# A change to a kernel

A Trainium2 kernel in raw Bass. Each change is traced through the code before it is run; then its result is given, and at the end why.

## The inputs

From the reference program:

~~~python
kernel_name = 'mk_lm_tower_d1_tok_ids512_r4_9d927a'
~~~

The reference program's inputs, by name, type and shape:

~~~text
x: int32 [2, 2048]
L0_tok_weight: float32 [64, 128]
L0_tok_end_ids: int32 [2]
L0_attn_Wq: float32 [8, 16]
L0_attn_Wk: float32 [8, 16]
L0_attn_Wv: float32 [8, 16, 16]
L0_attn_Wm: float32 [128, 128]
L0_ffn_ln_g: float32 [128]
L0_ffn_ln_b: float32 [128]
L0_ffn_w_r: float32 [8, 128]
L0_ffn_b_r: float32 [8]
L0_ffn_W1: float32 [8, 128, 512]
L0_ffn_b1: float32 [8, 512]
L0_ffn_W2: float32 [8, 512, 128]
L0_ffn_b2: float32 [8, 128]
~~~

## The kernel

This version passes the check below. Parts that the changes do not touch are left out, as marked.

~~~python
from contextlib import ExitStack
import numpy as np
import concourse.bass as bass
from concourse import mybir
F32 = mybir.dt.float32
F32R = mybir.dt.float32r
BF16 = mybir.dt.bfloat16
I32 = mybir.dt.int32
ALU = mybir.AluOpType
ACT = mybir.ActivationFunctionType
AX = mybir.AxisListType
P = 128
B, T, D = 2, 2048, 128
SYM = 64
STATES = 3
CLS = STATES * SYM
ROWS = B * CLS
NT = ROWS // P
H, HD = 8, 16
HA = HD + 1
VB = 2 * HA
LOW = 32
KR = LOW + B * H
Q_HI, Q_LO = 2 * LOW, 3 * LOW
E, DH = 8, 512
FT = DH // P
J = T // P
EPS = 1e-5
HALF = 64
PAIRS = H // 2
# ... lines 31 to 35 left out
def build(nc, x, weight, end_ids, columns, wv, wm, b_r, w1, ffn_columns, w2, out):
    ctx = ExitStack()
    with ctx:
        def sb(name, shape, dt=F32):
            return ctx.enter_context(nc.sbuf_tensor(name, shape, dt))
        def sem(name):
            return ctx.enter_context(nc.semaphore(name))
        ps = ctx.enter_context(nc.psum_tensor("ps", [P, 8, BANK], F32))
        x_i = sb("x_i", [P, B, J], I32)
        ends_i = sb("ends_i", [P, 2], I32)
        emb = sb("emb", [SYM, D])
# ... lines 47 to 59 left out
        ident = sb("ident", [P, P])
        pick = sb("pick", [P, E], F32R)
        head_of_row = sb("head_of_row", [P, H])
        batch_of_row = sb("batch_of_row", [P, B])
        half_of_row = sb("half_of_row", [P, 2])
        iota_part = sb("iota_part", [P, 1])
        iota_row = sb("iota_row", [P, SYM], BF16)
        iota_code = sb("iota_code", [P, STATES])
        hot_id = sb("hot_id", [P, HT])
        head_mask = sb("head_mask", [P, H])
        batch_sel = sb("batch_sel", [B * STATES, 8, B, H], BF16)
        own_batch = sb("own_batch", [B * STATES, B])
        state_absent = sb("state_absent", [B * STATES, STATES])
        before = sb("before", [P, E, E])
        neg_half = sb("neg_half", [P, NT])
# ... lines 75 to 81 stand in the diff
        no_end = sb("no_end", [P, B, J])
        local = sb("local", [P, B, J])
        final = sb("final", [P, B, J])
        state = sb("state", [P, B, J])
        cls = sb("cls", [P, B, J])
        hot_code = sb("hot_code", [P, J, B, STATES], BF16)
# ... lines 88 to 90 left out
        carry = sb("carry", [P, B])
        count_row = sb("count_row", [B * STATES, 2, SYM])
        is_absent = sb("is_absent", [B * STATES, SYM])
        penalty = sb("penalty", [B * STATES, STATES, SYM], BF16)
        cls_row = sb("cls_row", [B * J, P], BF16)
        cls_dram = nc.dram_tensor("cls_dram", [1, B * J * P], BF16).ap()
        hot = sb("hot", [P, HT, J, P], F32R)
        end_hot = sb("end_hot", [SYM, 4])
        gather = sb("gather", [SYM, 4, SYM])
        stats = sb("stats", [P, NT, 6])
        mv = sb("mv", [P, NT, 2])
        var = sb("var", [P, 2, NT])
        rstd = sb("rstd", [P, 2, NT])
        xn = sb("xn", [P, 2, D])
        xn_t = sb("xn_t", [P, 2 * P])
        xn_twice = sb("xn_twice", [P, STATES, 2, SYM])
        h0 = sb("h0", [P, NT, D])
        u_h0 = sb("u_h0", [P, NT, D])
        kq_cols = sb("kq_cols", [P, 4, LOW])
        keys_hl = sb("keys_hl", [P, STATES, SYM], F32R)
        key_side = sb("key_side", [P, STATES, H, SYM], F32R)
        query_side = sb("query_side", [P, ROWS], F32R)
        count = sb("count", [P, B * STATES])
        v_rows = sb("v_rows", [P, STATES * D])
        count_half = sb("count_half", [P, B * STATES, 2])
        v_cnt = sb("v_cnt", [P, STATES, PAIRS, P])
        base_scale = sb("base_scale", [P, NT])
# ... lines 118 to 127 stand in the diff
        rden = sb("rden", [P, NT, PAIRS, 2])
        heads = sb("heads", [P, NT, PAIRS, 2, HD])
        heads_t = sb("heads_t", [P, NT, P])
        h1 = sb("h1", [P, NT, D])
        stats3 = sb("stats3", [P, NT, 6])
# ... lines 133 to 141 left out
        tie = xn[:].rearrange("p k d -> p (k d)")[:, 0:NT * E * E].rearrange("p (t o e) -> p t o e", t=NT, o=E)
# ... lines 143 to 160 left out
        x_in = sem("x_in")
        end_in = sem("end_in")
        emb_in = sem("emb_in")
# ... lines 164 to 172 left out
        iota_ready = sem("iota_ready")
# ... lines 174 to 176 left out
        gather_ready = sem("gather_ready")
        h0_done = sem("h0_done")
        h0_ready = sem("h0_ready")
        var_ready = sem("var_ready")
        rstd_ready = sem("rstd_ready")
        var3_ready = sem("var3_ready")
        rstd3_ready = sem("rstd3_ready")
        xn_ready = sem("xn_ready")
        xf_ready = sem("xf_ready")
        xnt_done = sem("xnt_done")
        xnt_ready = sem("xnt_ready")
        twice_ready = sem("twice_ready")
        kq_zero = sem("kq_zero")
        kq_ready = sem("kq_ready")
        row_masks = sem("row_masks")
        query_zero = sem("query_zero")
        batch_rows = sem("batch_rows")
# ... lines 194 to 200 stand in the diff
        direct_done = sem("direct_done")
        closest_ready = sem("closest_ready")
        turned_done = sem("turned_done")
        square_ready = sem("square_ready")
        near_ready = sem("near_ready")
# ... lines 206 to 210 left out
        total_ready = sem("total_ready")
        total_done = sem("total_done")
        carry_ready = sem("carry_ready")
        carry_done = sem("carry_done")
        hot_ready = sem("hot_ready")
        countrow_done = sem("countrow_done")
        countrow_ready = sem("countrow_ready")
        penalty_ready = sem("penalty_ready")
        keyrow_done = sem("keyrow_done")
        key_split = sem("key_split")
        count_done = sem("count_done")
        cls_ready = sem("cls_ready")
        clsrow_done = sem("clsrow_done")
        clsrow_ready = sem("clsrow_ready")
# ... lines 225 to 263 left out
        mixed_done = sem("mixed_done")
        table_ready = sem("table_ready")
        y_done = sem("y_done")
        y_hi = sem("y_hi")
# ... lines 268 to 274 stand in the diff
        O_BANKS = (7, 6)
        CHAIN_BANKS = (3, 0, 3)
        ROUTE_BANKS = (4, 5, 4)
        TILE_COLS = (slice(0, P), slice(P, 2 * P), slice(HALF, HALF + P))
        HOT_RUN = J // 2
        HOT_STEPS = HT * J // HOT_RUN
        Y_GROUPS = B * J // 2
# ... lines 282 to 285 left out
        def tile(i):
            return slice(i * P, (i + 1) * P)
        def att_bank(i):
            return CHAIN_BANKS[i]
        def direct_bank(n):
            return ps[:, DIRECT_BANKS[n % 2], 0:CLS * 2]
        def turned_bank(n):
            return ps[:, TURNED_BANKS[n % 3], 0:ROWS]
        block = ctx.enter_context(nc.Block())
        @block.sync
        def _(sp):
            sp.dma_start(x_i[:], x.rearrange("b (p j) -> p b j", p=P)).then_inc(x_in, 16)
            sp.dma_start(emb[:], weight).then_inc(emb_in, 16)
# ... lines 299 to 305 left out
            sp.wait_ge(clsrow_ready, 1)
            sp.dma_start(cls_dram.rearrange("o (k p) -> (o k) p", p=P), cls_row[:]).then_inc(clsdram_out, 16)
            sp.wait_ge(clsdram_out, 16)
            sp.dma_start(cls_all[:].rearrange("p k t -> p (k t)"),
                         cls_dram.to_broadcast([P, B * J * P])).then_inc(clsall_in, 16)
            for n, (g, size) in enumerate(OUTPUTS):
                b, j = g * 2 // J, g * 2 % J
                sp.wait_ge(y_ready, g + size)
                sp.dma_start(out[b].rearrange("(p j) d -> p j d", j=J)[:, j:j + 2 * size, :],
                             y[:, b, j:j + 2 * size, :]).then_inc(y_out, 16)
            sp.wait_ge(y_out, 16 * len(OUTPUTS))
        @block.gpsimd
        def _(pool):
            n = 0
            def step(ins):
                nonlocal n
                n += 1
                ins.then_inc(pool_step, 1)
            def settle():
                pool.wait_ge(pool_step, n)
            G = nc.gpsimd
            step(G.memset(ident[:], 0.0))
            G.memset(pick[:].bitcast(F32), 0.0).then_inc(pick_zero, 1)
            G.memset(kq_cols[:], 0.0).then_inc(kq_zero, 1)
            G.memset(query_side[:].bitcast(F32), 0.0).then_inc(query_zero, 1)
            step(G.memset(head_mask[:], 1.0))
            settle()
            G.affine_select(out=ident[:], in_=ident[:], compare_op=ALU.not_equal, fill=1.0,
# ... lines 334 to 336 left out
            G.iota(iota_row[:], pattern=[[1, SYM]], base=0, channel_multiplier=0,
                   allow_small_or_imprecise_dtypes=True).then_inc(iota_ready, 1)
            step(G.affine_select(out=head_mask[:], in_=head_mask[:], compare_op=ALU.is_ge, fill=0.0,
                                 base=0, pattern=[[-HD, H]], channel_multiplier=1))
            settle()
            G.affine_select(out=head_mask[:], in_=head_mask[:], compare_op=ALU.is_ge, fill=0.0,
                            base=HD - 1, pattern=[[HD, H]], channel_multiplier=-1).then_inc(mask_ready, 1)
            G.iota(iota_code[:], pattern=[[1, STATES]], base=0, channel_multiplier=0,
                   allow_small_or_imprecise_dtypes=True).then_inc(iota_ready, 1)
# ... lines 346 to 353 left out
            settle()
            step(G.affine_select(out=batch_sel[:, 0:3, 0], in_=batch_sel[:, 0:3, 0], compare_op=ALU.is_ge, fill=0.0,
                                 base=STATES - 1, pattern=[[0, 3], [0, H]], channel_multiplier=-1))
            step(G.affine_select(out=batch_sel[:, 0:3, 1], in_=batch_sel[:, 0:3, 1], compare_op=ALU.is_ge, fill=0.0,
                                 base=-STATES, pattern=[[0, 3], [0, H]], channel_multiplier=1))
# ... lines 359 to 362 left out
            for b in range(B):
# ... lines 364 to 366 left out
                settle()
# ... lines 368 to 370 left out
            settle()
            G.memset(keys_hl[Q_HI:Q_HI + H].bitcast(F32), -1.0).then_inc(key_zero, 1)
            G.memset(keys_hl[Q_LO:Q_LO + H].bitcast(F32), -1.0).then_inc(key_zero, 1)
# ... lines 374 to 376 left out
            G.tensor_tensor(rstd[:, 1, 0:2], var[:, 1, 0:2], neg_half[:, 0:2], ALU.pow).then_inc(rstd_ready, 1)
            def low_w1(e):
                pool.wait_ge(w1_hi_ready, e + 1)
                G.tensor_tensor(w1_lo[:, e], w1_f[:, e], w1_hi[:, e].bitcast(F32), ALU.subtract).then_inc(w1_lo_ready, 1)
# ... lines 381 to 386 left out
            G.tensor_tensor(rstd[:, 0], var[:, 0], neg_half[:], ALU.pow).then_inc(rstd_ready, 1)
            def weigh_counts():
                pool.wait_ge(values_copied, 2)
                pool.wait_ge(row_masks, 2)
                step(G.tensor_tensor(count_half[:], count[:].unsqueeze(2)
                                     .to_broadcast([P, B * STATES, 2]), half_of_row[:].unsqueeze(1)
                                     .to_broadcast([P, B * STATES, 2]), ALU.mult))
                settle()
                pool.wait_ge(value_zero, 1)
                for b in range(B):
                    G.tensor_copy(v_cnt[:, :, :, b * VB:(b + 1) * VB].rearrange("p s k (m e) -> p s k m e", m=2)[..., HD],
                                  count_half[:, b * STATES:(b + 1) * STATES].unsqueeze(2)
                                  .to_broadcast([P, STATES, PAIRS, 2])).then_inc(v_ready, 1)
            def weigh_values(b):
                heads_of = [P, PAIRS, 2, HD]
                for st in range(STATES):
                    G.tensor_tensor(v_cnt[:, st, :, b * VB:(b + 1) * VB].rearrange("p k (m e) -> p k m e", m=2)[..., 0:HD],
                                    v_rows[:, st * D:(st + 1) * D].rearrange("p (k m e) -> p k m e", k=PAIRS, m=2),
                                    count_half[:, b * STATES + st].unsqueeze(1).unsqueeze(3).to_broadcast(heads_of),
                                    ALU.mult).then_inc(v_ready, 1)
# ... lines 407 to 415 left out
            def sum_up(e):
# ... lines 417 to 421 left out
                G.tensor_tensor(acc[:], acc[:], term[:, e % 2], ALU.add).then_inc(acc_ready, 1)
            for e in range(E - 2):
                sum_up(e)
        @block.scalar
        def _(act):
            act.dma_start(ends_i[:], end_ids.to_broadcast([P, 2])).then_inc(end_in, 16)
            act.dma_start(cols[:], columns).then_inc(cols_in, 16)
            for dst, src in ((wm_sb[:], wm), (br_row[:], b_r.to_broadcast([P, E])), (ffn_cols[:], ffn_columns)):
                act.dma_start(dst, src).then_inc(small_in, 16)
            act.wait_ge(ident_ready, 2)
            nc.scalar.activation(warm[:], iota_part[:], ACT.Exp, scale=-1.0)
            act.wait_ge(query_zero, 1)
# ... lines 434 to 441 stand in the diff
            for n, (a, z) in enumerate(((0, 2), (2, 3))):
                act.wait_ge(h0_done, n + 1)
                nc.scalar.activation(h0[:, a:z], ps[:, BK_H0, a * D:z * D].rearrange("p (t d) -> p t d", d=D),
                                     ACT.Copy).then_inc(h0_ready, 1)
            def high_w1(e):
                act.wait_ge(w1_in[e // 2], 16)
                nc.scalar.activation(w1_hi[:, e], w1_f[:, e], ACT.Copy).then_inc(w1_hi_ready, 1)
            def squares(n):
                k, st = n // STATES, n % STATES
                act.wait_ge(turned_done, n + 1)
                nc.scalar.activation(prob[:, k, st], turned_bank(n), ACT.Square, scale=0.5).then_inc(square_ready, 1)
            def spread_near(i):
                act.wait_ge(closest_ready, PAIRS * (i + 1))
                nc.scalar.activation(near[:, i], closest[:, i].unsqueeze(2).to_broadcast([P, H, SYM]), ACT.Square,
# ... lines 456 to 460 left out
            def turn_heads(i):
                act.wait_ge(headst_done, i + 1)
                nc.scalar.activation(heads_t[:, i], ps[:, att_bank(i), 2 * P:3 * P], ACT.Copy).then_inc(headst_ready, 1)
            def take_residual(i):
                act.wait_ge(att_done, i + 1)
                nc.scalar.activation(h1[:, i], ps[:, att_bank(i), 3 * P:4 * P], ACT.Copy).then_inc(h1_ready, 1)
            def take_rows(i):
# ... lines 468 to 488 stand in the diff
                                     scale=head_of_row[:, h:h + 1]).then_inc(last_side, 1)
            spread_keys(H - 2)
            spread_keys(H - 1)
            act.wait_ge(cols_in, 16)
            squares(0)
            squares(1)
            act.wait_ge(count_done, 1)
# ... lines 496 to 504 stand in the diff
            for n in range(9, 12):
                squares(n)
                exps(0, n - 9)
            exps(0, 3)
# ... lines 509 to 528 left out
            def take_gates(e):
# ... lines 530 to 532 left out
                nc.scalar.activation(gate_bc[:, e % 2], ps[:, 6, 0:ROWS], ACT.Copy).then_inc(gateb_ready, 1)
            for e in range(E):
                for f in range(FT):
# ... lines 536 to 541 left out
                    if e == 2 and f == 0:
                        act.wait_ge(baset_done, 1)
                        nc.scalar.activation(acc[:], ps[:, 6, 0:ROWS], ACT.Copy).then_inc(baset_ready, 1)
# ... lines 545 to 548 left out
            for g in range(Y_GROUPS):
                act.wait_ge(y_done, g + 1)
                nc.scalar.activation(y[:, g * 2 // J, g * 2 % J:g * 2 % J + 2],
                                     ps[:, (g + NT) % 8, :].rearrange("p (j k d) -> p j k d", j=2, k=2)[:, :, 0],
                                     ACT.Copy).then_inc(y_hi, 1)
        @block.vector
        def _(dve):
            n = 0
            def step(ins):
                nonlocal n
                n += 1
                ins.then_inc(dve_step, 1)
# ... lines 561 to 602 stand in the diff
            step(V.tensor_scalar(total_none[:], total_row[:], 0.0, None, ALU.is_equal))
# ... lines 604 to 639 stand in the diff
            V.tensor_scalar(kq_cols[:, 0:2, 0:B * H].rearrange("p g (b h) -> p g b h", b=B),
                            head_mask[:].unsqueeze(1).unsqueeze(1).to_broadcast([P, 2, B, H]), wk_col, None,
# ... lines 642 to 647 stand in the diff
            dve.wait_ge(xnt_done, 1)
            V.tensor_copy(xn_t[:], ps[:, BK_XNT, 0:2 * P]).then_inc(xnt_ready, 1)
            V.scalar_tensor_tensor(out=cls[:], in0=state[:], scalar=float(SYM), in1=x_f[:], op0=ALU.mult,
                                   op1=ALU.add).then_inc(cls_ready, 1)
            dve.wait_ge(h0_ready, 2)
            step(V.bn_stats(stats[:, 2], h0[:, 2]))
            settle()
            step(V.bn_aggr(mv[:, 2], stats[:, 2]))
            settle()
            V.tensor_scalar(var[:, 0], mv[:, :, 1], EPS, None, ALU.add).then_inc(var_ready, 1)
            dve.wait_ge(select_ready, 1)
            dve.wait_ge(countrow_done, 1)
            counts = [B * STATES, 2, SYM]
            V.tensor_scalar(count_row[:], ps[0:B * STATES, BK_CNT, 128:128 + SYM].unsqueeze(1).to_broadcast(counts),
                            own_batch[:, 0:1], None, ALU.mult).then_inc(countrow_ready, 1)
            dve.wait_ge(countrow_ready, 1)
            V.scalar_tensor_tensor(out=count_row[:], in0=ps[0:B * STATES, BK_CNT, 128 + SYM:128 + 2 * SYM].unsqueeze(1)
                                   .to_broadcast(counts), scalar=own_batch[:, 1:2], in1=count_row[:], op0=ALU.mult,
                                   op1=ALU.add).then_inc(countrow_ready, 1)
            dve.wait_ge(countrow_ready, 2)
            step(V.tensor_scalar(is_absent[:], count_row[:, 0], 0.0, None, ALU.is_equal))
            settle()
# ... lines 670 to 685 stand in the diff
            V.tensor_copy(keys_hl[0:KR], key_rows[0:KR]).then_inc(key_split, 1)
            dve.wait_ge(key_split, 1)
# ... lines 688 to 699 stand in the diff
                                head_of_row[:, 2 * k:2 * k + 2].unsqueeze(1).unsqueeze(3).to_broadcast(pair),
                                ALU.mult).then_inc(side_ready, 1)
            def closest_keys(i, k):
                n = i * PAIRS + k
                dve.wait_ge(direct_done, n + 1)
                V.tensor_reduce(closest[:, i, 2 * k:2 * k + 2],
                                direct_bank(n).rearrange("p (s m c) -> p m s c", s=STATES, m=2), AX.XY, ALU.min,
                                apply_absolute_value=True).then_inc(closest_ready, 1)
            def shift(i, k):
# ... lines 709 to 711 left out
                V.tensor_tensor(p, p, ps[:, NEAR_BANKS[i], k * P:(k + 1) * P].unsqueeze(1).to_broadcast([P, STATES, P]),
                                ALU.subtract).then_inc(shift_ready, 1)
            def class_ids():
                for t, a, z, own, first in ((0, 0, P, 1, 0), (1, 0, HALF, 1, P), (1, HALF, P, 0, -1), (2, 0, HALF, 0, -1),
                                            (2, HALF, P, 1, -HALF), (3, 0, P, 1, HALF)):
                    step(V.tensor_scalar(hot_id[a:z, t:t + 1], iota_part[a:z], float(own), float(first), ALU.mult,
                                         ALU.add))
            def normalise_heads(i):
# ... lines 720 to 725 left out
                settle()
                for a, z, b in rows:
                    V.tensor_tensor(heads[a:z, i], o[a:z, b, :, :, 0:HD], rden[a:z, i].unsqueeze(3)
                                    .to_broadcast([z - a, PAIRS, 2, HD]), ALU.mult).then_inc(heads_ready, 1)
            def residual(i):
# ... lines 731 to 733 left out
                V.tensor_scalar(var3[:, i, 1:2], mv3[:, i, 1:2], 1.0 + EPS, EPS * EPS, ALU.mult, ALU.add).then_inc(var3_ready, 1)
                V.tensor_scalar(var3[:, i, 0:1], mv3[:, i, 1:2], EPS, None, ALU.add).then_inc(var3_ready, 1)
            def double_norm(i):
                dve.wait_ge(rstd3_ready, 2 * i + 1)
                V.tensor_scalar(hn[:, i], h1[:, i], mv3[:, i, 0:1], rstd3[:, i, 1:2], ALU.subtract, ALU.mult).then_inc(hn_ready, 1)
            def split_rows(i):
                c = slice(i * P, (i + 1) * P)
# ... lines 741 to 743 left out
                V.tensor_tensor(hn_lo[:, c], hn_t[:, c], hn_hi[:, c].bitcast(F32), ALU.subtract).then_inc(hn_split, 1)
            def read_logits(i):
                dve.wait_ge(logit_done, i + 1)
                V.tensor_tensor(logit[:, i], ps[:, ROUTE_BANKS[i], P:P + E], br_row[:], ALU.add).then_inc(logit_read, 1)
            def base_rows(i):
                dve.wait_ge(rstd3_ready, 2 * i + 2)
                step(V.tensor_scalar(w_ln[:, i], h1[:, i], mv3[:, i, 0:1], rstd3[:, i, 0:1], ALU.subtract, ALU.mult))
# ... lines 751 to 760 stand in the diff
                shift(0, k)
                closest_keys(2, k)
            for k in range(PAIRS):
                shift(1, k)
# ... lines 765 to 785 left out
            step(V.tensor_reduce(top[:, :, 0], logit[:], AX.X, ALU.max))
            settle()
            V.tensor_tensor(shifted[:], logit[:], top[:].to_broadcast([P, NT, E]), ALU.subtract).then_inc(shifted_ready, 1)
            pairs = [P, NT, E, E]
            other = logit[:].unsqueeze(2).to_broadcast(pairs)
            own = logit[:].unsqueeze(3).to_broadcast(pairs)
            step(V.tensor_tensor(tie, other, own, ALU.is_equal))
            step(V.tensor_tensor(above[:], other, own, ALU.is_gt))
            settle()
            step(V.tensor_tensor(tie, tie, before[:].unsqueeze(1).to_broadcast(pairs), ALU.mult))
            settle()
            step(V.tensor_tensor(above[:], above[:], tie, ALU.add))
            settle()
            step(V.tensor_reduce(rank[:], above[:], AX.X, ALU.add))
            settle()
            dve.wait_ge(gexp_ready, 1)
            step(V.scalar_tensor_tensor(out=chosen[:], in0=rank[:], scalar=2.0, in1=e_exp[:], op0=ALU.is_lt,
                                        op1=ALU.mult))
            settle()
            step(V.tensor_reduce(gsum[:, :, 0], chosen[:], AX.X, ALU.add))
            settle()
            step(V.reciprocal(grec[:], gsum[:]))
            settle()
            dve.wait_ge(gate_zero, 1)
            twice = [P, NT, 2, E]
            V.tensor_tensor(gate[:, :, 0:2 * LOW].rearrange("p t (g e) -> p t g e", e=LOW)[:, :, :, 0:E], chosen[:].unsqueeze(2).to_broadcast(twice),
                            grec[:].unsqueeze(3).to_broadcast(twice), ALU.mult).then_inc(gate_ready, 1)
            def weigh(e, rows=slice(0, ROWS)):
# ... lines 814 to 817 left out
                V.scalar_tensor_tensor(out=term[:, e % 2, rows], in0=ps[:, 4 + e % 2, rows],
                                       scalar=b2_col[:, e:e + 1], in1=gate_bc[:, e % 2, rows],
                                       op0=ALU.add, op1=ALU.mult).then_inc(term_ready, 1)
            def one_hot(g):
                t, j = g // (J // HOT_RUN), g % (J // HOT_RUN) * HOT_RUN
                dve.wait_ge(clsall_in, 16)
                k = t // 2 * J + j
                V.tensor_scalar(hot[:, t, j:j + HOT_RUN], cls_all[:, k:k + HOT_RUN],
                                hot_id[:, t:t + 1], None, ALU.is_equal).then_inc(hot_out, 1)
            base_rows(2)
            dve.wait_ge(pick_zero, 1)
            V.tensor_copy(pick[0:LOW], ident[0:LOW, 0:E]).then_inc(pick_ready, 1)
            V.tensor_copy(pick[LOW:GR], ident[LOW:GR, LOW:GR]).then_inc(pick_ready, 1)
# ... lines 831 to 833 left out
            V.tensor_tensor(gates_hl[LOW:GR], ps[LOW:GR, 6, 0:ROWS], gates_hl[LOW:GR].bitcast(F32),
                            ALU.subtract).then_inc(gate_split, 1)
            class_ids()
            settle()
# ... lines 838 to 843 left out
            first, last = slice(0, 2 * P), slice(2 * P, ROWS)
            weigh(E - 1, first)
            weigh(E - 1, last)
            for n, (a, z) in enumerate(((0, 2), (2, 3))):
# ... lines 848 to 850 left out
                V.tensor_tensor(tab[:, a:z, 1], ps[:, a:z, 0:D], tab[:, a:z, 0].bitcast(F32), ALU.subtract).then_inc(table_ready, 1)
            for g in range(Y_GROUPS):
                dve.wait_ge(y_hi, g + 1)
                dst = y[:, g * 2 // J, g * 2 % J:g * 2 % J + 2]
                V.tensor_tensor(dst, ps[:, (g + NT) % 8, :].rearrange("p (j k d) -> p j k d", j=2, k=2)[:, :, 1], dst,
                                ALU.add).then_inc(y_ready, 1)
# ... lines 857 to 900 stand in the diff
                for st in range(STATES):
                    mm = M(ps[:, BK_QV, st * D:(st + 1) * D], xn_twice[:, st].rearrange("p m c -> p (m c)"), wv_diag[:],
                           start=True, stop=True)
                mm.then_inc(v_done, 1)
# ... lines 905 to 909 left out
            def direct(n):
# ... lines 911 to 913 left out
                if n == 0:
                    pe.wait_ge(query_split, 2)
# ... lines 916 to 918 left out
                M(direct_bank(n), query_side[:, tile(i)],
                  key_side[:, :, 2 * k:2 * k + 2].rearrange("p s m c -> p s (m c)"), start=True,
                  stop=True).then_inc(direct_done, 1)
            def turned(n):
                k, st = n // STATES, n % STATES
# ... lines 924 to 931 stand in the diff
                  start=True, stop=True).then_inc(turned_done, 1)
            def turn_near(i):
                pe.wait_ge(near_ready, i + 1)
                if i == 0:
                    pe.wait_ge(key_split, 2)
                elif i == 1:
                    pe.wait_ge(square_ready, PAIRS * STATES - 2)
                for k in range(PAIRS):
                    mm = nc.tensor.transpose(ps[:, NEAR_BANKS[i], k * P:(k + 1) * P],
                                             near[:, i, 2 * k:2 * k + 2].rearrange("p m c -> p (m c)"), ident[:])
                mm.then_inc(neart_done, 1)
            def weighted(i, k):
                pe.wait_ge(prob_ready, i * PAIRS + k + 1)
                if i == 0 and k == 0:
                    pe.wait_ge(clsrow_ready, 1)
# ... lines 947 to 949 left out
                for st in range(STATES):
                    mm = M(ps[:, O_BANKS[i % 2], k * P:(k + 1) * P], prob[:, k, st, tile(i)], v_cnt[:, st, k],
                           start=(st == 0), stop=(st == STATES - 1))
                mm.then_inc(o_done, 1)
            def turn_back(i):
# ... lines 955 to 957 left out
                nc.tensor.transpose(ps[:, att_bank(i), 2 * P:3 * P], heads[:, i].rearrange("p k m d -> p (k m d)"),
                                    ident[:]).then_inc(headst_done, 1)
            def output(i):
# ... lines 961 to 964 left out
                M(ps[:, att_bank(i), 3 * P:4 * P], heads_t[:, i], wm_sb[:], start=True, stop=False)
                M(ps[:, att_bank(i), 3 * P:4 * P], ident[:], u_h0[:, i], start=False, stop=True).then_inc(att_done, 1)
            def turn_rows(i):
# ... lines 968 to 970 left out
                nc.tensor.transpose(ps[:, ROUTE_BANKS[i], 0:P], hn[:, i], ident[:]).then_inc(hnt_done, 1)
            def route(i):
                pe.wait_ge(hnt_ready, i + 1)
                M(ps[:, ROUTE_BANKS[i], P:P + E], hn_t[:, i * P:(i + 1) * P], wr_t, start=True, stop=True).then_inc(logit_done, 1)
# ... lines 975 to 1004 left out
            def up(e, f, rows=slice(0, ROWS)):
# ... lines 1006 to 1010 left out
                c = slice(f * P, (f + 1) * P)
                M(dst, w1_hi[:, e, c], hn_hi[:, rows], start=True, stop=False)
                M(dst, w1_hi[:, e, c], hn_lo[:, rows], start=False, stop=False)
                return M(dst, w1_lo[:, e, c], hn_hi[:, rows], start=False, stop=True)
            def down(e, f):
# ... lines 1016 to 1020 left out
                M(ps[:, 4 + e % 2, 0:ROWS], w2_f[:, e, f], hid[:, e % 2, f], start=(f == 0),
                  stop=(f == FT - 1)).then_inc(down_done, 1)
            def gates(e):
# ... lines 1024 to 1028 left out
                M(ps[:, 6, 0:ROWS], pick[:, e:e + 1].to_broadcast([P, P]), gates_hl[:], start=True,
                  stop=True).then_inc(gateb_done, 1)
            early_rows, late_rows = slice(0, 2 * P), slice(2 * P, ROWS)
# ... lines 1032 to 1038 left out
            for f in range(FT):
                up(0, f, late_rows if f < FT - 1 else slice(0, ROWS)).then_inc(up_done, 1)
            def turn_base():
                pe.wait_ge(gate_split, 2)
                pe.wait_ge(base_ready, NT)
                for i in range(NT):
                    mm = nc.tensor.transpose(ps[:, 6, i * P:(i + 1) * P], base[:, i], ident[:])
                mm.then_inc(baset_done, 1)
            def turn_gates():
                pe.wait_ge(gate_ready, 1)
                for i in range(NT):
                    nc.tensor.transpose(ps[:, 6, i * P:(i + 1) * P], gate[:, i], ident[:]).then_inc(gatet_done, 1)
# ... lines 1051 to 1067 left out
            for n, tiles in enumerate(((0, 1), (2,))):
                pe.wait_ge(term_ready, E - 1)
                for i in tiles:
                    M(ps[:, i, 0:D], term[:, E % 2, i * P:(i + 1) * P], ident[:], start=True, stop=False)
                pe.wait_ge(acc_ready, E - 2)
                for i in tiles:
                    M(ps[:, i, 0:D], acc[:, i * P:(i + 1) * P], ident[:], start=False, stop=False)
                pe.wait_ge(term_ready, E + n)
                for i in tiles:
                    mm = M(ps[:, i, 0:D], term[:, (E - 1) % 2, i * P:(i + 1) * P], ident[:], start=False, stop=True)
                mm.then_inc(mixed_done, 1)
            pe.wait_ge(hot_out, HOT_STEPS)
            for g in range(Y_GROUPS):
# ... lines 1081 to 1085 left out
                for k in range(2):
                    dst = ps[:, (g + NT) % 8, k * 2 * D:(k + 1) * 2 * D]
                    for n, (t, i) in enumerate((whole, shared)):
                        mm = M(dst, hot[:, t, j0 + k], tab[:, i].rearrange("p k d -> p (k d)"), start=(n == 0), stop=(n == 1))
                mm.then_inc(y_done, 1)
# ... lines 1091 to 1117 left out
~~~

## The check

Each version is built for the chip and then run in the instruction-level simulator with its race detector on. The run must end, and the outputs must be finite and agree with the reference within bounds. A version can fail by a data race, a semaphore race, a deadlock, NaN or inf, wrong values, a read of memory that it has not written, or a refusal by the build. The simulator fills memory that was never written with NaN and refuses most reads of bytes that still belong to an earlier tile.

## Change 1, to the kernel above

~~~diff
--- before.py
+++ after.py
@@ -75,7 +75,6 @@
         warm = sb("warm", [P, 1])
         warm2 = sb("warm2", [P, 1])
         x_f = sb("x_f", [P, B, J])
-        x_b = sb("x_b", [P, B * J], BF16)
         ends_f = sb("ends_f", [P, 2])
         code0 = sb("code0", [P, B, J])
         code = sb("code", [P, B, J])
@@ -118,10 +117,8 @@
         base_shift = sb("base_shift", [P, NT])
         prob = sb("prob", [P, PAIRS, STATES, ROWS])
         prob_flat = prob[:].rearrange("p k s q -> p (k s q)")
-        iota_sym = (prob_flat[:, 0:SYM * B * J // 2].bitcast(BF16)
-                    .rearrange("p (c t) -> p c t", c=SYM))
-        hot_sym = (prob_flat[:, SYM * B * J // 2:SYM * B * J].bitcast(BF16)
-                   .rearrange("p (c t) -> p c t", c=SYM))
+        hot_sym = (prob_flat[:, 0:SYM * B * J // 2].bitcast(BF16)
+                   .rearrange("p (j b c) -> p j b c", j=J, b=B))
         closest = sb("closest", [P, NT, H])
         near = sb("near", [P, NT, H, SYM])
         cls_all = sb("cls_all", [P, B * J, P], BF16)
@@ -194,7 +191,7 @@
         queryrow_done = sem("queryrow_done")
         query_split = sem("query_split")
         value_zero = sem("value_zero")
-        xb_ready = sem("xb_ready")
+        code_ready = sem("code_ready")
         moments_done = sem("moments_done")
         side_ready = sem("side_ready")
         last_side = sem("last_side")
@@ -268,7 +265,7 @@
         y_ready = sem("y_ready")
         dve_step = sem("dve_step")
         BK_H0, BK_XNT, BK_QV, BK_CNT, BK_CHAIN = 4, 5, 6, 7, 3
-        BK_QUERY, BK_KEY = 4, 3
+        BK_QUERY, BK_KEY, BK_CLS = 4, 3, 2
         DIRECT_BANKS = (0, 1)
         TURNED_BANKS = (2, 4, 5)
         NEAR_BANKS = (3, 2, 1)
@@ -434,8 +431,6 @@
             act.wait_ge(row_masks, 1)
             nc.scalar.activation(query_side[0:KR].rearrange("p (b q) -> p b q", b=B),
                                  batch_of_row[0:KR].unsqueeze(2).to_broadcast([KR, B, CLS]), ACT.Copy).then_inc(batch_rows, 1)
-            act.wait_ge(xf_ready, 1)
-            nc.scalar.activation(x_b[:], x_f[:].rearrange("p b j -> p (b j)"), ACT.Copy).then_inc(xb_ready, 1)
             nc.scalar.activation(v_cnt[:, :, :, B * VB:P].rearrange("p s k n -> p (s k) n"),
                                  ident[:, 0:P - B * VB].unsqueeze(1).to_broadcast([P, STATES * PAIRS, P - B * VB]),
                                  ACT.Copy, scale=0.0).then_inc(value_zero, 1)
@@ -468,21 +463,26 @@
                 act.wait_ge(hnt_done, i + 1)
                 nc.scalar.activation(hn_t[:, tile(i)], ps[:, ROUTE_BANKS[i], 0:P], ACT.Identity, scale=g_col,
                                      bias=b_col).then_inc(hnt_ready, 1)
-            for e in range(E):
-                high_w1(e)
             def residual_base(i):
                 if i == 0:
                     act.wait_ge(base_coef, 1)
                 nc.scalar.activation(u_h0[:, i], h0[:, i], ACT.Identity, scale=base_scale[:, i:i + 1],
                                      bias=base_shift[:, i:i + 1]).then_inc(u_ready, 1)
-            for i in range(NT):
-                residual_base(i)
+            for e in range(4):
+                high_w1(e)
+            act.wait_ge(xnt_ready, 1)
+            nc.scalar.activation(xn_twice[:], ps[:, BK_XNT, 0:CLS].rearrange("p (s c) -> p s c", s=STATES).unsqueeze(2)
+                                 .to_broadcast([P, STATES, 2, SYM]), ACT.Copy).then_inc(twice_ready, 1)
+            high_w1(4)
+            act.wait_ge(queryrow_done, 1)
+            nc.scalar.activation(query_side[Q_HI:Q_LO + H].rearrange("p (b q) -> p b q", b=B),
+                                 ps[Q_HI:Q_LO + H, BK_QUERY, 0:CLS].unsqueeze(1).to_broadcast([Q_LO + H - Q_HI, B, CLS]),
+                                 ACT.Copy).then_inc(query_split, 1)
+            high_w1(5)
             act.wait_ge(clsrow_done, 1)
-            nc.scalar.activation(cls_row[:], ps[0:B * J, BK_CNT, 384:512], ACT.Copy).then_inc(clsrow_ready, 1)
-            act.wait_ge(keyrow_done, 1)
-            nc.scalar.activation(query_side[Q_HI:Q_LO + H].rearrange("p (b q) -> p b q", b=B),
-                                 ps[Q_HI:Q_LO + H, BK_KEY, 0:CLS].unsqueeze(1).to_broadcast([Q_LO + H - Q_HI, B, CLS]),
-                                 ACT.Copy).then_inc(query_split, 1)
+            nc.scalar.activation(cls_row[:], ps[0:B * J, BK_CLS, 0:P], ACT.Copy).then_inc(clsrow_ready, 1)
+            high_w1(6)
+            high_w1(7)
             def spread_keys(h):
                 act.wait_ge(key_split, 2)
                 nc.scalar.activation(key_side[:, :, h], keys_hl[:].bitcast(F32), ACT.Copy,
@@ -496,9 +496,13 @@
             nc.scalar.activation(count[:], ps[:, BK_CNT, 256:256 + B * STATES], ACT.Copy).then_inc(values_copied, 1)
             act.wait_ge(v_done, 1)
             nc.scalar.activation(v_rows[:], ps[:, BK_QV, 0:STATES * D], ACT.Copy).then_inc(values_copied, 1)
-            for n in range(2, 5):
-                squares(n)
+            squares(2)
+            residual_base(0)
+            squares(3)
+            residual_base(1)
+            squares(4)
             spread_near(0)
+            residual_base(2)
             for n in range(5, 9):
                 squares(n)
             spread_near(1)
@@ -561,42 +565,41 @@
             def settle():
                 dve.wait_ge(dve_step, n)
             V = nc.vector
-            dve.wait_ge(iota_ready, 1)
-            step(V.tensor_copy(iota_sym, iota_row[:].unsqueeze(2).to_broadcast([P, SYM, B * J])))
             step(V.memset(end_hot[:], 0.0))
             step(V.memset(carry_row[:, P:P + 1], 0.0))
-            dve.wait_ge(end_in, 16)
-            step(V.tensor_copy(ends_f[:], ends_i[:]))
             dve.wait_ge(ident_ready, 2)
             V.tensor_reduce(batch_of_row[:], ident[:].rearrange("p (j b h) -> p b j h", b=B, h=H), AX.XY,
                             ALU.add).then_inc(row_masks, 1)
-            settle()
+            step(V.tensor_reduce(head_of_row[:], ident[:].rearrange("p (j h) -> p h j", h=H), AX.X, ALU.add))
+            V.tensor_reduce(half_of_row[:], ident[:].rearrange("p (m c) -> p m c", m=2), AX.X, ALU.add).then_inc(row_masks, 1)
+            dve.wait_ge(end_in, 16)
+            step(V.tensor_copy(ends_f[:], ends_i[:]))
+            dve.wait_ge(x_in, 16)
+            V.tensor_copy(x_f[:], x_i[:]).then_inc(xf_ready, 1)
+            settle()
+            dve.wait_ge(xf_ready, 1)
+            step(V.tensor_scalar(code0[:], x_f[:], ends_f[:, 0:1], 2.0, ALU.is_equal, ALU.mult))
+            settle()
+            step(V.scalar_tensor_tensor(out=code[:], in0=x_f[:], scalar=ends_f[:, 1:2], in1=code0[:],
+                                        op0=ALU.is_equal, op1=ALU.max))
+            settle()
+            step(V.tensor_scalar(no_end[:], code[:], 0.0, None, ALU.is_equal))
+            settle()
+            for b in range(B):
+                V.tensor_tensor_scan(local[:, b, ::-1], no_end[:, b, ::-1], code[:, b, ::-1], 0.0,
+                                     ALU.mult, ALU.add).then_inc(total_ready, 1)
             for s, k in ((1, 1), (2, 0)):
                 step(V.tensor_scalar(end_hot[:, s:s + 1], iota_part[0:SYM], ends_f[0:SYM, k:k + 1], 1.5,
                                      ALU.is_equal, ALU.mult))
-            dve.wait_ge(x_in, 16)
-            V.tensor_copy(x_f[:], x_i[:]).then_inc(xf_ready, 1)
             settle()
             blocks = [SYM, 4, SYM]
             V.tensor_tensor(gather[:], ident[0:SYM, 0:SYM].unsqueeze(1).to_broadcast(blocks),
                             end_hot[:].unsqueeze(2).to_broadcast(blocks), ALU.add).then_inc(gather_ready, 1)
-            dve.wait_ge(xf_ready, 1)
-            step(V.tensor_scalar(code0[:], x_f[:], ends_f[:, 0:1], 2.0, ALU.is_equal, ALU.mult))
-            settle()
-            step(V.scalar_tensor_tensor(out=code[:], in0=x_f[:], scalar=ends_f[:, 1:2], in1=code0[:],
-                                        op0=ALU.is_equal, op1=ALU.max))
-            settle()
-            step(V.tensor_scalar(no_end[:], code[:], 0.0, None, ALU.is_equal))
-            settle()
-            for b in range(B):
-                V.tensor_tensor_scan(local[:, b, ::-1], no_end[:, b, ::-1], code[:, b, ::-1], 0.0,
-                                     ALU.mult, ALU.add).then_inc(total_ready, 1)
-            def hot_symbols(b):
-                half = slice(b * J, (b + 1) * J)
-                V.tensor_tensor(hot_sym[:, :, half], x_b[:, half].unsqueeze(1).to_broadcast([P, SYM, J]),
-                                iota_sym[:, :, half], ALU.is_equal).then_inc(hot_ready, 1)
-            dve.wait_ge(xb_ready, 1)
-            hot_symbols(0)
+            def hot_symbols(q):
+                c = slice(q * J // 4, (q + 1) * J // 4)
+                block = [P, J // 4, B, SYM]
+                V.tensor_tensor(hot_sym[:, c], x_f[:].rearrange("p b j -> p j b")[:, c].unsqueeze(3).to_broadcast(block),
+                                iota_row[:].unsqueeze(1).unsqueeze(1).to_broadcast(block), ALU.is_equal).then_inc(hot_ready, 1)
             dve.wait_ge(total_done, 1)
             step(V.tensor_copy(total_row[:], ps[0:B, BK_CNT, 0:P]))
             settle()
@@ -604,36 +607,34 @@
             settle()
             V.tensor_tensor_scan(carry_row[:, 0:P][:, ::-1], total_none[:, ::-1], total_row[:, ::-1], 0.0,
                                  ALU.mult, ALU.add).then_inc(carry_ready, 1)
+            dve.wait_ge(iota_ready, 2)
+            hot_symbols(0)
             def moments(src, i, st, m):
                 step(V.bn_stats(st[:, i], src))
                 settle()
                 step(V.bn_aggr(m[:, i], st[:, i]))
                 settle()
+            dve.wait_ge(carry_done, 1)
+            step(V.tensor_copy(carry[:], ps[:, BK_XNT, 2 * P:2 * P + B]))
+            settle()
+            for b in range(B):
+                step(V.tensor_tensor_scan(final[:, b, ::-1], no_end[:, b, ::-1], code[:, b, ::-1],
+                                          carry[:, b:b + 1], ALU.mult, ALU.add))
+            settle()
+            step(V.tensor_tensor(state[:], final[:], no_end[:], ALU.mult))
+            settle()
+            codes = [P, J, B, STATES]
+            V.tensor_tensor(hot_code[:], state[:].rearrange("p b j -> p j b").unsqueeze(3).to_broadcast(codes),
+                            iota_code[:].unsqueeze(1).unsqueeze(1).to_broadcast(codes), ALU.is_equal).then_inc(code_ready, 1)
             dve.wait_ge(h0_ready, 1)
             for i in range(2):
                 V.bn_stats(stats[:, i], h0[:, i]).then_inc(moments_done, 1)
-            dve.wait_ge(carry_done, 1)
-            step(V.tensor_copy(carry[:], ps[:, BK_XNT, 2 * P:2 * P + B]))
-            settle()
-            for b in range(B):
-                step(V.tensor_tensor_scan(final[:, b, ::-1], no_end[:, b, ::-1], code[:, b, ::-1],
-                                          carry[:, b:b + 1], ALU.mult, ALU.add))
-            settle()
-            step(V.tensor_tensor(state[:], final[:], no_end[:], ALU.mult))
             dve.wait_ge(moments_done, 2)
             for i in range(2):
                 step(V.bn_aggr(mv[:, i], stats[:, i]))
             settle()
             V.tensor_scalar(var[:, 1, 0:2], mv[:, 0:2, 1], 1.0 + EPS, EPS * EPS, ALU.mult, ALU.add).then_inc(var_ready, 1)
-            dve.wait_ge(iota_ready, 2)
-            codes = [P, J, B, STATES]
-            V.tensor_tensor(hot_code[:], state[:].rearrange("p b j -> p j b").unsqueeze(3).to_broadcast(codes),
-                            iota_code[:].unsqueeze(1).unsqueeze(1).to_broadcast(codes), ALU.is_equal).then_inc(hot_ready, 1)
             hot_symbols(1)
-            dve.wait_ge(rstd_ready, 1)
-            for i in range(2):
-                V.tensor_scalar(xn[:, i], h0[:, i], mv[:, i, 0:1], rstd[:, 1, i:i + 1], ALU.subtract,
-                                ALU.mult).then_inc(xn_ready, 1)
             dve.wait_ge(cols_in, 16)
             dve.wait_ge(mask_ready, 1)
             dve.wait_ge(kq_zero, 1)
@@ -642,6 +643,12 @@
                             ALU.mult).then_inc(kq_ready, 1)
             V.tensor_scalar(kq_cols[:, 2:4, 0:H], head_mask[:].unsqueeze(1).to_broadcast([P, 2, H]), wq_col, None,
                             ALU.mult).then_inc(kq_ready, 1)
+            hot_symbols(2)
+            dve.wait_ge(rstd_ready, 1)
+            for i in range(2):
+                V.tensor_scalar(xn[:, i], h0[:, i], mv[:, i, 0:1], rstd[:, 1, i:i + 1], ALU.subtract,
+                                ALU.mult).then_inc(xn_ready, 1)
+            hot_symbols(3)
             dve.wait_ge(wv_in, 16)
             V.tensor_tensor(wv_diag[:].rearrange("p (h e) -> p h e", h=H), wv_rows[:].unsqueeze(1).to_broadcast([P, H, HD]),
                             head_mask[:].unsqueeze(2).to_broadcast([P, H, HD]), ALU.mult).then_inc(diag_ready, 1)
@@ -670,16 +677,16 @@
             pens = [B * STATES, STATES, SYM]
             V.tensor_tensor(penalty[:], is_absent[:].unsqueeze(1).to_broadcast(pens),
                             state_absent[:].unsqueeze(2).to_broadcast(pens), ALU.mult).then_inc(penalty_ready, 1)
-            V.tensor_copy(xn_twice[:], ps[:, BK_XNT, 0:CLS].rearrange("p (s c) -> p s c", s=STATES).unsqueeze(2)
-                          .to_broadcast([P, STATES, 2, SYM])).then_inc(twice_ready, 1)
-            step(V.tensor_reduce(head_of_row[:], ident[:].rearrange("p (j h) -> p h j", h=H), AX.X, ALU.add))
-            V.tensor_reduce(half_of_row[:], ident[:].rearrange("p (m c) -> p m c", m=2), AX.X, ALU.add).then_inc(row_masks, 1)
+            dve.wait_ge(query_split, 1)
+            V.tensor_tensor(query_side[Q_LO:Q_LO + H].rearrange("p (b q) -> p b q", b=B),
+                            ps[Q_LO:Q_LO + H, BK_QUERY, 0:CLS].unsqueeze(1).to_broadcast([H, B, CLS]),
+                            query_side[Q_LO:Q_LO + H].bitcast(F32).rearrange("p (b q) -> p b q", b=B),
+                            ALU.subtract).then_inc(query_split, 1)
             def residual_coefficients():
                 dve.wait_ge(rstd_ready, 2)
                 step(V.tensor_scalar(base_scale[:], rstd[:, 0], 1.0, None, ALU.add))
                 V.scalar_tensor_tensor(out=base_shift[:], in0=mv[:, :, 0], scalar=-1.0, in1=rstd[:, 0], op0=ALU.mult,
                                        op1=ALU.mult).then_inc(base_coef, 1)
-            residual_coefficients()
             dve.wait_ge(keyrow_done, 1)
             dve.wait_ge(key_zero, 2)
             key_rows = ps[:, BK_KEY, 0:CLS].rearrange("p (s c) -> p s c", s=STATES)
@@ -688,12 +695,6 @@
             V.tensor_tensor(keys_hl[LOW:KR], key_rows[LOW:KR], keys_hl[LOW:KR].bitcast(F32), ALU.subtract).then_inc(key_split, 1)
             dve.wait_ge(key_split, 2)
             settle()
-            def query_low():
-                dve.wait_ge(query_split, 1)
-                V.tensor_tensor(query_side[Q_LO:Q_LO + H].rearrange("p (b q) -> p b q", b=B),
-                                ps[Q_LO:Q_LO + H, BK_KEY, 0:CLS].unsqueeze(1).to_broadcast([H, B, CLS]),
-                                query_side[Q_LO:Q_LO + H].bitcast(F32).rearrange("p (b q) -> p b q", b=B),
-                                ALU.subtract).then_inc(query_split, 1)
             def spread_keys(k):
                 pair = [P, STATES, 2, SYM]
                 V.tensor_tensor(key_side[:, :, 2 * k:2 * k + 2], keys_hl[:].bitcast(F32).unsqueeze(2).to_broadcast(pair),
@@ -751,10 +752,10 @@
                 settle()
                 V.tensor_tensor(base[:, i], h1[:, i], w_ln[:, i], ALU.add).then_inc(base_ready, 1)
             spread_keys(0)
-            query_low()
             spread_keys(1)
+            spread_keys(2)
             closest_keys(0, 0)
-            spread_keys(2)
+            residual_coefficients()
             for u in range(1, 2 * PAIRS):
                 closest_keys(u // PAIRS, u % PAIRS)
             for k in range(PAIRS):
@@ -857,44 +858,50 @@
         @block.tensor
         def _(pe):
             M = nc.tensor.matmul
-            pe.wait_ge(emb_in, 16)
-            pe.wait_ge(gather_ready, 1)
             gathered = gather[:].rearrange("k s c -> k (s c)")
             def embed(i):
                 return M(ps[:, BK_H0, i * D:(i + 1) * D], gathered[:, TILE_COLS[i]], emb[:], start=True, stop=True)
-            embed(0)
-            embed(1).then_inc(h0_done, 1)
+            def emit_counts(q):
+                pe.wait_ge(hot_ready, q + 1)
+                for j in range(q * J // 4, (q + 1) * J // 4):
+                    mm = M(ps[0:B * STATES, BK_CNT, 128:128 + B * SYM], hot_code[:, j].rearrange("p b s -> p (b s)"),
+                           hot_sym[:, j].rearrange("p b c -> p (b c)"), start=(j == 0), stop=(j == J - 1))
+                return mm
             pe.wait_ge(total_ready, B)
             pe.wait_ge(ident_ready, 2)
             nc.tensor.transpose(ps[0:B, BK_CNT, 0:P], local[:, :, 0], ident[:]).then_inc(total_done, 1)
-            pe.wait_ge(h0_ready, 1)
-            embed(2).then_inc(h0_done, 1)
+            pe.wait_ge(emb_in, 16)
+            pe.wait_ge(gather_ready, 1)
+            embed(0)
+            embed(1).then_inc(h0_done, 1)
             pe.wait_ge(carry_ready, 1)
             nc.tensor.transpose(ps[:, BK_XNT, 2 * P:2 * P + B], carry_row[:, 1:P + 1],
                                 ident[0:B, 0:B]).then_inc(carry_done, 1)
-            pe.wait_ge(hot_ready, 3)
-            for j in range(J):
-                if j == J // 2:
-                    for i in range(2):
-                        pe.wait_ge(xn_ready, i + 1)
-                        xt = nc.tensor.transpose(ps[:, BK_XNT, i * P:(i + 1) * P], xn[:, i], ident[:])
-                    xt.then_inc(xnt_done, 1)
-                mm = M(ps[0:B * STATES, BK_CNT, 128:128 + B * SYM], hot_code[:, j].rearrange("p b s -> p (b s)"),
-                       hot_sym[:].rearrange("p c (b j) -> p j b c", b=B)[:, j], start=(j == 0), stop=(j == J - 1))
-            mm.then_inc(countrow_done, 1)
+            pe.wait_ge(h0_ready, 1)
+            embed(2).then_inc(h0_done, 1)
+            pe.wait_ge(code_ready, 1)
+            for q in range(3):
+                emit_counts(q)
+            for i in range(2):
+                pe.wait_ge(xn_ready, i + 1)
+                xt = nc.tensor.transpose(ps[:, BK_XNT, i * P:(i + 1) * P], xn[:, i], ident[:])
+            xt.then_inc(xnt_done, 1)
+            emit_counts(3).then_inc(countrow_done, 1)
             pe.wait_ge(xnt_ready, 1)
             pe.wait_ge(kq_ready, 2)
             kq = kq_cols[:].rearrange("p g n -> p (g n)")
+            pe.wait_ge(h0_ready, 2)
+            M(ps[:, BK_QUERY, 0:CLS], kq, xn_t[:, 0:CLS], start=True, stop=True).then_inc(queryrow_done, 1)
             M(ps[:, BK_KEY, 0:CLS], kq, xn_t[:, 0:CLS], start=True, stop=False)
+            pe.wait_ge(cls_ready, 1)
+            nc.tensor.transpose(ps[0:B * J, BK_CLS, 0:P], cls[:].rearrange("p b j -> p (b j)"),
+                                ident[:]).then_inc(clsrow_done, 1)
             pe.wait_ge(penalty_ready, 1)
             M(ps[:, BK_KEY, 0:CLS], batch_sel[:].rearrange("k g b h -> k (g b h)"),
               penalty[:].rearrange("k s c -> k (s c)"), start=False, stop=True).then_inc(keyrow_done, 1)
             pe.wait_ge(countrow_ready, 2)
             M(ps[:, BK_CNT, 256:256 + B * STATES], count_row[:].rearrange("k m c -> k (m c)"),
               ident[0:B * STATES, 0:B * STATES], start=True, stop=True).then_inc(count_done, 1)
-            pe.wait_ge(cls_ready, 1)
-            nc.tensor.transpose(ps[0:B * J, BK_CNT, 384:512], cls[:].rearrange("p b j -> p (b j)"),
-                                ident[:]).then_inc(clsrow_done, 1)
             def values():
                 pe.wait_ge(diag_ready, 1)
                 pe.wait_ge(twice_ready, 1)
@@ -924,8 +931,10 @@
                 wait_side(k)
                 if n >= 3:
                     pe.wait_ge(square_ready, n - 2)
+                elif n == 0:
+                    pe.wait_ge(clsrow_ready, 1)
                 elif n == 1:
-                    pe.wait_ge(h0_ready, 2)
+                    pe.wait_ge(query_split, 2)
                 elif n == 2:
                     pe.wait_ge(twice_ready, 1)
                 M(turned_bank(n), key_side[:, st, 2 * k:2 * k + 2].rearrange("p m c -> p (m c)"), query_side[:],
~~~

### Trace

1. Hunks in order.
 - Buffers: `x_b` goes. `iota_sym` goes, and `hot_sym` becomes a (j b c) view at the start of `prob_flat`.
 - Semaphores: `xb_ready` becomes `code_ready`. Banks: `BK_CLS = 2` is added.
 - ACT: the `x_b` copy goes. `high_w1` is split 0-3, 4, 5, 6, 7 around three PSUM reads: `xn_twice` from bank 5, the query rows from bank 4, and `cls_row` from bank 2. `residual_base` moves between the squares.
 - DVE start: the row masks and scans come first, and `hot_symbols(q)` runs in four quarters.
 - DVE middle: `hot_code` comes earlier, `xn` later, and the `query_side` low part reads `BK_QUERY`. `residual_coefficients` now follows `closest_keys(0, 0)`, and `spread_keys(2)` precedes it.
 - PE: `emit_counts` runs by quarter, with a separate query matmul in bank 4 and the class transpose in bank 2. `turned(0)` waits on `clsrow_ready` and `turned(1)` on `query_split`.

2. `hot_sym` shape. SYM*B*J/2 = 1024 fp32, which is 2048 bf16 = 16*2*64. `prob_flat` holds 4*3*384 = 4608 fp32, so the view fits. For q=0, c is 0:4; q=1, 4:8; q=3, 12:16. All four writes have block [P,4,2,64]. `x_f` permuted to p j b gives [P,4,2], broadcast on the last axis; `iota_row` [P,64] gets two unit axes. The rank equals that of the existing `hot_code` instruction. One input is fp32 and the other bf16. Each stream is converted to fp32 on load, and ids 0 to 63 are exact in both. Both inputs start at partition 0, so the hang over differing quadrants does not arise.

3. Does the count matmul keep its meaning? `hot_sym[:, j]` flattens to (b c) = 128 columns, written to 128:256 of bank 7. The stationary `hot_code[:, j]` has 6 columns. Quarter 0 covers j=0..3 with start at j=0, quarter 2 covers 8..11, and quarter 3 ends at j=15 with stop. Between quarters 2 and 3 the transposes write bank 5. By the Trainium skill's PSUM page a first matmul clears bits in its own bank only, so the open group in bank 7 survives.

4. Who orders those reads? `hot_ready` reaches 1, 2, 3, 4 from DVE alone, and PE waits for q+1. `code_ready` covers `hot_code`. `hot_symbols(0)` follows `dve.wait_ge(iota_ready, 2)` and the earlier wait for `xf_ready`, so `iota_row` and `x_f` are complete. The removed `x_b` leaves no printed reader.

5. Could `squares(0)` overwrite `hot_sym` in `prob` too soon? It writes floats 0:384 after `turned_done` 1. `turned(0)` is issued on PE after `emit_counts(3)`, and matmuls complete in program order. The alias is ordered.

6. DVE start. `ends_f` is stepped and `settle()` precedes `code0`; `xf_ready` covers `x_f`. `code` and `no_end` are each settled before the scans. `end_hot` is memset as a step, then settled long before its columns are written, and settled again before `gather`. `iota_part` was covered by `ident_ready` 2 in the ACT warm-up as well, and DVE waits for it first. The `row_masks` increments come from one FIFO engine, `batch_of_row` first, so ACT's wait for 1 means the right tile. `head_of_row` is a step; DVE settles before `spread_keys`, and ACT's `key_split` 2 comes from an instruction issued after many such settles.

7. Bank 7 at the beginning: PE transposes totals to 0:P, and DVE reads them into `total_row` and settles. `emit_counts(0)` waits on `code_ready`, incremented later on DVE, so the read is over. Count matmul columns 256:262 wait for `countrow_ready` 2, after both DVE reads. The class transpose no longer shares this bank.

8. Bank 5: the carry transpose is read by DVE and settled, and the `xn` transposes wait for `xn_ready`, which is later on DVE. `xn_t` is read first; ACT's `xn_twice` read waits for `xnt_ready` 1, so two readers never meet. The next PE writer, `turned(2)`, waits for `twice_ready`. `values()` has that wait too.

9. Bank 4: `embed(2)` waits for `h0_ready` 1, and the query matmul waits for `h0_ready` 2, after both ACT reads. ACT reads rows 64:104 after `queryrow_done`, and DVE reads 96:104 after `query_split` 1. `turned(1)` waits for `query_split` 2, and `turned(4)` for `square_ready` 2. No pair is left open.

10. Banks 2 and 3: `BK_CLS` is read by ACT before `clsrow_ready`, and `turned(0)` waits for that. The key matmul opens in bank 3 with stop=False; the class transpose then goes to bank 2, so the bits in bank 3 survive until the penalty matmul with start=False. `turn_near(0)` writes bank 3 after `key_split` 2, and nobody reads the query rows there any longer.

11. Are the query values the same? They used to come from `BK_KEY` after the penalty. The printed selects of `batch_sel` work on groups 0:3, rows 0:48, while the query rows begin at 64. The lines giving groups 3 and up are left out. The query without a penalty is the intended quantity either way.

12. `query_side` in `turned(0)`: is it complete? `direct(0)` waits for `query_split` 2. The order of `direct` and `turned` calls is left out. `turned` has no such printed wait at n=0, but `direct(0)` going first, an order that the diff leaves alone, covers it.

13. Deadlock, early part. PE: totals need DVE scans only; gather needs no PE. `total_done` releases `carry_ready`, and `carry_done` precedes PE's wait for `h0_ready` 1. ACT's h0 copies need `row_masks` 1 and `query_zero`. DVE then waits for `h0_ready` 1 and `rstd_ready` 1; before the latter it has issued `hot_symbols(2)`, so PE runs three quarters. `xn_ready` releases the transposes; `hot_symbols(3)` releases quarter 3.

14. Deadlock, middle. DVE gives `xnt_ready` and `cls_ready` before waiting for `h0_ready` 2. PE gives `queryrow_done` and `clsrow_done` without needing the penalty. ACT therefore reaches `query_split` 1, on which DVE now waits right after `penalty_ready`. Only w1 loads stand between ACT's steps; their issue lines are not printed.

15. Could Pool close a ring? `low_w1(e)` needs `w1_hi_ready`, and some may precede the second `rstd` write. `high_w1(4..7)` now wait on `xnt_ready`, `queryrow_done` and `clsrow_done`, which need only `rstd_ready` 1. That write stands above `low_w1`'s definition. So `rstd_ready` 2 arrives, and DVE's `residual_coefficients` proceeds.

16. ACT's `residual_base(0)` now waits for `base_coef` behind `squares(2)`. DVE needs only `closest_keys(0, 0)`, thus `direct(0)`, whose `query_split` and side waits come from earlier work. `turned(2)` needs `twice_ready`, long given. `spread_near(0)` needs four `closest_ready`, which DVE issues without ACT. `residual_base(1)` and `(2)` read settled coefficients, covered by `base_coef` from the same FIFO engine after a stepped `base_scale`. Is `base_scale` complete when `base_coef` fires? It is issued one instruction earlier on strict FIFO DVE, in the same pair as before.

17. Weighing: no fault follows from the printed lines. The riskiest new access is the class transpose in bank 2 beside `turned(0)`, closed by `elif n == 0: pe.wait_ge(clsrow_ready, 1)`. Next is `hot_sym` over `prob`, closed by PE order and `turned_done`. What remains uncertain is the unseen direct/turned order and the w1 loads. The forecast is a pass.

Verdict before the run: it passes the check (chance of passing: 86 in 100).

### Result

The version passed the check. It also gave the right result on a Trainium2 chip.

## Why change 1 passed

A near version failed with a data race:

~~~text
PsumBankConflict: PSUM bank conflict (core 0): DVE READ(ps) and the earlier PE WRITE(ps) both use PSUM bank 7, partitions 0-31, and nothing orders them: the earlier instruction is PE instruction #26 and engine DVE is only synchronized with PE instructions through #23.
Prior Instruction I-876 :  PE Matmult wait:S[cls_ready]>=1 out=[dt.float32@ps_set+3968:[[4096, 32], [1, 128]]] in=[dt.float32@ident_set:[[128, 128], [1, 128]], dt.float32@cls_set:[[32, 128], [1, 32]]] start_tensor_calc=True stop_tensor_calc=True is_transpose=True tile_size=(128, 32) tile_position=(0, 0)  update:S[clsrow_done]++1
[cut]
~~~

From that version to this one:

~~~diff
--- before.py
+++ after.py
@@ -266,5 +266,5 @@
         dve_step = sem("dve_step")
         BK_H0, BK_XNT, BK_QV, BK_CNT, BK_CHAIN = 4, 5, 6, 7, 3
-        BK_QUERY, BK_KEY = 4, 3
+        BK_QUERY, BK_KEY, BK_CLS = 4, 3, 2
         DIRECT_BANKS = (0, 1)
         TURNED_BANKS = (2, 4, 5)
@@ -481,5 +481,5 @@
             high_w1(5)
             act.wait_ge(clsrow_done, 1)
-            nc.scalar.activation(cls_row[:], ps[0:B * J, BK_CNT, 384:512], ACT.Copy).then_inc(clsrow_ready, 1)
+            nc.scalar.activation(cls_row[:], ps[0:B * J, BK_CLS, 0:P], ACT.Copy).then_inc(clsrow_ready, 1)
             high_w1(6)
             high_w1(7)
@@ -895,5 +895,5 @@
             M(ps[:, BK_KEY, 0:CLS], kq, xn_t[:, 0:CLS], start=True, stop=False)
             pe.wait_ge(cls_ready, 1)
-            nc.tensor.transpose(ps[0:B * J, BK_CNT, 384:512], cls[:].rearrange("p b j -> p (b j)"),
+            nc.tensor.transpose(ps[0:B * J, BK_CLS, 0:P], cls[:].rearrange("p b j -> p (b j)"),
                                 ident[:]).then_inc(clsrow_done, 1)
             pe.wait_ge(penalty_ready, 1)
@@ -932,4 +932,6 @@
                 if n >= 3:
                     pe.wait_ge(square_ready, n - 2)
+                elif n == 0:
+                    pe.wait_ge(clsrow_ready, 1)
                 elif n == 1:
                     pe.wait_ge(query_split, 2)
~~~

The easiest place to break is the class transpose. In the passing kernel it wrote bank 7, columns 384:512, but stood behind `pe.wait_ge(countrow_ready, 2)`, so both DVE reads of the count rows were over. The change moves it ahead of the penalty matmul. `cls_ready` comes from DVE before those reads, and `countrow_done` lets them start, so nothing orders the transpose with them.

The near version shows this. Its PE instruction #26, with output `ps_set+3968` = 7*512 + 384, conflicts with a DVE read of bank 7, partitions 0-31. That read is likely one of the two that build `count_row`; the message does not print it. Disjoint columns do not help: the message names bank and partitions, and the PSUM page says guard by bank and quadrant.

`BK_CLS` = 2 takes the transpose out of bank 7. Bank 2 is also `turned(0)`'s, so `pe.wait_ge(clsrow_ready, 1)` holds that matmul until ACT has read the class rows. The version without this wait was not run. The other moved reads hold too: the query rows in bank 4 are fenced by `query_split` 2 before `turned(1)`, and `xn_twice` in bank 5 by `twice_ready` before `turned(2)`.

The trace in hindsight. The forecast was right. Steps 7 and 10 decided it: bank 7 is no longer shared, and bank 2 is fenced by `clsrow_ready`.

Step 13: "totals need DVE scans only" is false; PE also waits for `ident_ready` 2.
Step 15: "which need only `rstd_ready` 1" is false; `queryrow_done` also needs `kq_ready` 2 and `h0_ready` 2, and `clsrow_done` needs `cls_ready`.
Step 16: "which DVE issues without ACT" is false; `direct(0)` needs `query_split` 2, which DVE gives only after ACT's first increment. ACT's work is earlier, so no ring closes.

Steps 11, 12 and 14 rested on left-out lines: the `batch_sel` groups, the direct/turned order and the w1 loads. The pass settles these doubts for the simulator; the separate chip run gave the right result.

To carry over. When a PE write to PSUM moves ahead of a wait, list what that wait protected by bank and 32-partition quadrant, not by column. If the write goes to another bank, check that its reader is fenced from that bank's next writer.
